# Rework of the DLRM tower's PSUM layout, pairwise interaction matmuls, one-hot pipeline, block size and work order

A Trainium2 kernel in raw Bass, reviewed for correctness before it was run.

## The reference

~~~python
import numpy as np
import jax
import jax.numpy as jnp
def _softmax(x, axis=-1):
    return jax.nn.softmax(x, axis=axis)
def _gelu(x):
    return jax.nn.gelu(x, approximate=True)
def _silu(x):
    return jax.nn.silu(x)
def _sigmoid(x):
    return jax.nn.sigmoid(x)
def _layernorm(x, axis=-1, eps=1e-05):
    m = jnp.mean(x, axis=axis, keepdims=True)
    v = jnp.var(x, axis=axis, keepdims=True)
    return (x - m) / jnp.sqrt(v + eps)
def _scatter_add(tgt, idx, src, axis=0):
    return tgt.at[idx].add(src)
def _segment_sum(src, seg, n):
    return jax.ops.segment_sum(src, seg, n)
kernel_name = 'mk_dlrm_tower_d1_rec_r8_6732dc'
def setup_inputs(seed: int=0):
    np.random.seed(seed)
    _w = jnp.asarray
    def _rec_inputs():
        import jax
        import jax.numpy as jnp
        _tk = jax.random.key(seed)
        ids = jnp.stack([jax.random.randint(jax.random.fold_in(_tk, 200 + f), (512,), 0, v, jnp.int32) for f, v in enumerate([1250, 1250, 1250, 12500, 125000, 1000, 1000, 1000, 1250, 12500, 1250, 1250, 1000, 1250, 1000, 1250, 1000, 1250, 1250, 12500, 1250, 1000, 1250, 1250, 1250, 1250])], axis=1)
        tbl_0 = 0.05 * jax.random.normal(jax.random.fold_in(_tk, 500 + 0), (1250, 128), jnp.float32)
        tbl_1 = 0.05 * jax.random.normal(jax.random.fold_in(_tk, 500 + 1), (1250, 128), jnp.float32)
        tbl_2 = 0.05 * jax.random.normal(jax.random.fold_in(_tk, 500 + 2), (1250, 128), jnp.float32)
        tbl_3 = 0.05 * jax.random.normal(jax.random.fold_in(_tk, 500 + 3), (12500, 128), jnp.float32)
        tbl_4 = 0.05 * jax.random.normal(jax.random.fold_in(_tk, 500 + 4), (125000, 128), jnp.float32)
        tbl_5 = 0.05 * jax.random.normal(jax.random.fold_in(_tk, 500 + 5), (1000, 128), jnp.float32)
        tbl_6 = 0.05 * jax.random.normal(jax.random.fold_in(_tk, 500 + 6), (1000, 128), jnp.float32)
        tbl_7 = 0.05 * jax.random.normal(jax.random.fold_in(_tk, 500 + 7), (1000, 128), jnp.float32)
        tbl_8 = 0.05 * jax.random.normal(jax.random.fold_in(_tk, 500 + 8), (1250, 128), jnp.float32)
        tbl_9 = 0.05 * jax.random.normal(jax.random.fold_in(_tk, 500 + 9), (12500, 128), jnp.float32)
        tbl_10 = 0.05 * jax.random.normal(jax.random.fold_in(_tk, 500 + 10), (1250, 128), jnp.float32)
        tbl_11 = 0.05 * jax.random.normal(jax.random.fold_in(_tk, 500 + 11), (1250, 128), jnp.float32)
        tbl_12 = 0.05 * jax.random.normal(jax.random.fold_in(_tk, 500 + 12), (1000, 128), jnp.float32)
        tbl_13 = 0.05 * jax.random.normal(jax.random.fold_in(_tk, 500 + 13), (1250, 128), jnp.float32)
        tbl_14 = 0.05 * jax.random.normal(jax.random.fold_in(_tk, 500 + 14), (1000, 128), jnp.float32)
        tbl_15 = 0.05 * jax.random.normal(jax.random.fold_in(_tk, 500 + 15), (1250, 128), jnp.float32)
        tbl_16 = 0.05 * jax.random.normal(jax.random.fold_in(_tk, 500 + 16), (1000, 128), jnp.float32)
        tbl_17 = 0.05 * jax.random.normal(jax.random.fold_in(_tk, 500 + 17), (1250, 128), jnp.float32)
        tbl_18 = 0.05 * jax.random.normal(jax.random.fold_in(_tk, 500 + 18), (1250, 128), jnp.float32)
        tbl_19 = 0.05 * jax.random.normal(jax.random.fold_in(_tk, 500 + 19), (12500, 128), jnp.float32)
        tbl_20 = 0.05 * jax.random.normal(jax.random.fold_in(_tk, 500 + 20), (1250, 128), jnp.float32)
        tbl_21 = 0.05 * jax.random.normal(jax.random.fold_in(_tk, 500 + 21), (1000, 128), jnp.float32)
        tbl_22 = 0.05 * jax.random.normal(jax.random.fold_in(_tk, 500 + 22), (1250, 128), jnp.float32)
        tbl_23 = 0.05 * jax.random.normal(jax.random.fold_in(_tk, 500 + 23), (1250, 128), jnp.float32)
        tbl_24 = 0.05 * jax.random.normal(jax.random.fold_in(_tk, 500 + 24), (1250, 128), jnp.float32)
        tbl_25 = 0.05 * jax.random.normal(jax.random.fold_in(_tk, 500 + 25), (1250, 128), jnp.float32)
        _rk = jax.random.fold_in(_tk, 7)
        r_dense_x = -0.000514642 + 1.00011 * jax.random.normal(jax.random.fold_in(_rk, 101), (512, 128), jnp.float32)
        W_top1 = 0.0456912 * jax.random.normal(jax.random.fold_in(_tk, 801), (479, 512), jnp.float32)
        W_top2 = 0.0441942 * jax.random.normal(jax.random.fold_in(_tk, 802), (512, 256), jnp.float32)
        W_top3 = 0.0625 * jax.random.normal(jax.random.fold_in(_tk, 803), (256, 1), jnp.float32)
        b_top1 = jnp.zeros((512,), jnp.float32)
        b_top2 = jnp.zeros((256,), jnp.float32)
        return (r_dense_x, ids, tbl_0, tbl_1, tbl_2, tbl_3, tbl_4, tbl_5, tbl_6, tbl_7, tbl_8, tbl_9, tbl_10, tbl_11, tbl_12, tbl_13, tbl_14, tbl_15, tbl_16, tbl_17, tbl_18, tbl_19, tbl_20, tbl_21, tbl_22, tbl_23, tbl_24, tbl_25, W_top1, b_top1, W_top2, b_top2, W_top3)
    r_dense_x, ids, tbl_0, tbl_1, tbl_2, tbl_3, tbl_4, tbl_5, tbl_6, tbl_7, tbl_8, tbl_9, tbl_10, tbl_11, tbl_12, tbl_13, tbl_14, tbl_15, tbl_16, tbl_17, tbl_18, tbl_19, tbl_20, tbl_21, tbl_22, tbl_23, tbl_24, tbl_25, W_top1, b_top1, W_top2, b_top2, W_top3 = _rec_inputs()
    def _L0_rec_setup():
        import jax, jax.numpy as jnp
        import numpy as np
        F = 26
        D = 128
        B = 2048
        _TRIU_I, _TRIU_J = np.triu_indices(F + 1, k=1)
        _TRIU_I = jnp.asarray(_TRIU_I)
        _TRIU_J = jnp.asarray(_TRIU_J)
        key = jax.random.key(seed)
        k1, k2 = jax.random.split(key)
        sparse_x = jax.random.normal(k1, (B, F, D), dtype=jnp.float32)
        dense_x = jax.random.normal(k2, (B, D), dtype=jnp.float32)
        return {'sparse_x': sparse_x, 'dense_x': dense_x}
    _L0_rec_all = _L0_rec_setup()
    _L0_rec_in = {k: v for k, v in _L0_rec_all.items() if k in ()}
    del _L0_rec_all
    return {'r_dense_x': r_dense_x, 'ids': ids, 'tbl_0': tbl_0, 'tbl_1': tbl_1, 'tbl_2': tbl_2, 'tbl_3': tbl_3, 'tbl_4': tbl_4, 'tbl_5': tbl_5, 'tbl_6': tbl_6, 'tbl_7': tbl_7, 'tbl_8': tbl_8, 'tbl_9': tbl_9, 'tbl_10': tbl_10, 'tbl_11': tbl_11, 'tbl_12': tbl_12, 'tbl_13': tbl_13, 'tbl_14': tbl_14, 'tbl_15': tbl_15, 'tbl_16': tbl_16, 'tbl_17': tbl_17, 'tbl_18': tbl_18, 'tbl_19': tbl_19, 'tbl_20': tbl_20, 'tbl_21': tbl_21, 'tbl_22': tbl_22, 'tbl_23': tbl_23, 'tbl_24': tbl_24, 'tbl_25': tbl_25, 'W_top1': W_top1, 'b_top1': b_top1, 'W_top2': W_top2, 'b_top2': b_top2, 'W_top3': W_top3}
def reference(r_dense_x, ids, tbl_0, tbl_1, tbl_2, tbl_3, tbl_4, tbl_5, tbl_6, tbl_7, tbl_8, tbl_9, tbl_10, tbl_11, tbl_12, tbl_13, tbl_14, tbl_15, tbl_16, tbl_17, tbl_18, tbl_19, tbl_20, tbl_21, tbl_22, tbl_23, tbl_24, tbl_25, W_top1, b_top1, W_top2, b_top2, W_top3):
    import jax
    import jax.numpy as jnp
    def _L0_rec_ref(sparse_x, dense_x):
        import jax, jax.numpy as jnp
        import numpy as np
        F = 26
        D = 128
        B = 2048
        _TRIU_I, _TRIU_J = np.triu_indices(F + 1, k=1)
        _TRIU_I = jnp.asarray(_TRIU_I)
        _TRIU_J = jnp.asarray(_TRIU_J)
        combined = jnp.concatenate([sparse_x, dense_x[:, None, :]], axis=1)
        interact = jnp.einsum('bfd,bgd->bfg', combined, combined)
        return interact[:, _TRIU_I, _TRIU_J]
    e = jnp.stack([tbl_0[ids[:, 0]], tbl_1[ids[:, 1]], tbl_2[ids[:, 2]], tbl_3[ids[:, 3]], tbl_4[ids[:, 4]], tbl_5[ids[:, 5]], tbl_6[ids[:, 6]], tbl_7[ids[:, 7]], tbl_8[ids[:, 8]], tbl_9[ids[:, 9]], tbl_10[ids[:, 10]], tbl_11[ids[:, 11]], tbl_12[ids[:, 12]], tbl_13[ids[:, 13]], tbl_14[ids[:, 14]], tbl_15[ids[:, 15]], tbl_16[ids[:, 16]], tbl_17[ids[:, 17]], tbl_18[ids[:, 18]], tbl_19[ids[:, 19]], tbl_20[ids[:, 20]], tbl_21[ids[:, 21]], tbl_22[ids[:, 22]], tbl_23[ids[:, 23]], tbl_24[ids[:, 24]], tbl_25[ids[:, 25]]], axis=1)
    z = _L0_rec_ref(e, r_dense_x)
    z = z.reshape(z.shape[0], -1)
    h = jnp.concatenate([z, r_dense_x], axis=1)
    h = jnp.maximum(h @ W_top1 + b_top1, 0.0)
    h = jnp.maximum(h @ W_top2 + b_top2, 0.0)
    y = h @ W_top3
    return y
_drawn_inputs = setup_inputs
def setup_inputs(seed=0):
    import zlib
    import numpy as np
    out = dict(_drawn_inputs(seed))
    spreads = {'b_top1': (0.0, 0.1), 'b_top2': (0.0, 0.1)}
    factors = {}
    for name, (base, spread) in spreads.items():
        noise = np.random.default_rng([zlib.crc32(name.encode()), seed]).standard_normal(out[name].shape)
        drawn = base * np.exp(spread * noise) if base else spread * noise
        out[name] = jnp.asarray(drawn.astype(out[name].dtype))
    for name, factor in factors.items():
        out[name] = (out[name] * factor).astype(out[name].dtype)
    return out
~~~

## The kernel before

This version passed the check below.

~~~python
import numpy as np
from contextlib import ExitStack
import concourse.bass as bass
from concourse import mybir
F32 = mybir.dt.float32
BF16 = mybir.dt.bfloat16
I32 = mybir.dt.int32
I16 = mybir.dt.int16
ALU = mybir.AluOpType
ACT = mybir.ActivationFunctionType
P = 128
B = 512
D = 128
FEATURES = 26
ROWS = [1250, 1250, 1250, 12500, 125000, 1000, 1000, 1000, 1250, 12500, 1250, 1250, 1000,
        1250, 1000, 1250, 1000, 1250, 1250, 12500, 1250, 1000, 1250, 1250, 1250, 1250]
ONEHOT = [5, 6, 7, 12, 14]
GATHERED = [f for f in range(FEATURES) if f not in ONEHOT]
NG, NH = len(GATHERED), len(ONEHOT)
SLOTS = NG + NH + 1
SLOT_FEATURE = GATHERED + ONEHOT + [FEATURES]
PAD = 32
VH = 1000
HC = 8
HP = VH // HC
PARTS = 3
SG = P // NG
NGATHER = -(-B // SG)
STEP_SAMPLES = 2 * SG
STEPS = -(-B // STEP_SAMPLES)
GROUP = 4
UNITS = -(-STEPS // 2)
CQ = 7
XROWS = PAD - SLOTS
H1, H2 = 512, 256
C1, C2 = H1 // P, H2 // P
BLOCK_STEPS = 10
BLOCKS = -(-STEPS // BLOCK_STEPS)
BN = BLOCK_STEPS * STEP_SAMPLES
G_RING = 14
G_SEMS = 8
H_RING = 3
def gather_samples(g):
    return min(SG, B - g * SG)
def step_samples(k):
    return min(STEP_SAMPLES, B - k * STEP_SAMPLES)
def step_gathers(k):
    return [g for g in (2 * k, 2 * k + 1) if g < NGATHER]
def block_samples(n):
    return min(BN, B - n * BN)
def block_units(n):
    return min((n + 1) * BLOCK_STEPS // 2, UNITS)
def columns(j):
    return min(CQ, SLOTS - j * CQ)
def tower(nc, table, gather_ids, gather_rows, hot_tables, hot_ids, x_t, x_rows, w1, b1, w2, b2, w3, out):
    with ExitStack() as ctx:
        def sb(name, shape, dt):
            return ctx.enter_context(nc.sbuf_tensor(name, shape, dt))
        def pb(name, shape, dt):
            return ctx.enter_context(nc.psum_tensor(name, shape, dt))
        def sem(name):
            return ctx.enter_context(nc.semaphore(name))
        ids_raw = sb("ids_raw", [SG * NG, NGATHER], I32)
        ids_rows = sb("ids_rows", [SG * NG, 2], F32)
        ids_clamped = sb("ids_clamped", [SG * NG, NGATHER], I32)
        row_ids = sb("row_ids", [SG * NG, NGATHER], I32)
        gathered = sb("gathered", [SG * NG, G_RING * 2, D], F32)
        identity = sb("identity", [P, P], F32)
        hot_raw = sb("hot_raw", [HP, NH, B], I32)
        hot_clamped = sb("hot_clamped", [HP, NH, B], I16)
        chunk_row_i = sb("chunk_row_i", [HP, HC], I32)
        chunk_row = sb("chunk_row", [HP, HC], F32)
        tab = sb("tab", [HP, NH, HC * D], F32)
        part = sb("part", [HP, H_RING, PARTS, HC * D], BF16)
        mask = sb("mask", [HP, H_RING, HC, B], BF16)
        x_sb = sb("x_sb", [D, B], F32)
        emb = sb("emb", [D, B, PAD], F32)
        z = sb("z", [P, CQ, B], F32)
        w1_sb = sb("w1_sb", [P, CQ, H1], F32)
        w2_sb = sb("w2_sb", [P, C1, H2], F32)
        w3_sb = sb("w3_sb", [P, C2], F32)
        b1_sb = sb("b1_sb", [P, C1], F32)
        b2_sb = sb("b2_sb", [P, C2], F32)
        h1 = sb("h1", [P, C1, BN], F32)
        h2 = sb("h2", [P, C2, BN], F32)
        y = sb("y", [1, B], F32)
        p_t = pb("p_t", [P, 2, 512], F32)
        p_z = pb("p_z", [P, 4, 512], F32)
        p_a = pb("p_a", [P, 512], F32)
        p_b = pb("p_b", [P, 512], F32)
        p_hot = [p_a, p_b]
        ids_in = sem("ids_in")
        hot_ids_in = [sem(f"hot_ids_in{e}") for e in range(NH)]
        tab_in = [sem(f"tab_in{e}") for e in range(NH)]
        x_in = sem("x_in")
        dense_in = sem("dense_in")
        iota_done = sem("iota_done")
        zeroed = sem("zeroed")
        identity_ready = sem("identity_ready")
        ids_step = sem("ids_step")
        ids_ready = sem("ids_ready")
        gather_in = [sem(f"gather_in{i}") for i in range(G_SEMS)]
        chunk_row_ready = sem("chunk_row_ready")
        hot_ids_ready = sem("hot_ids_ready")
        mask_ready = sem("mask_ready")
        high_ready = sem("high_ready")
        rest_ready = sem("rest_ready")
        mid_ready = sem("mid_ready")
        low_ready = sem("low_ready")
        hot_done = sem("hot_done")
        hot_copied = sem("hot_copied")
        pad_ready = sem("pad_ready")
        x_copied = sem("x_copied")
        t_done = sem("t_done")
        t_copied = sem("t_copied")
        inter_done = sem("inter_done")
        z_low_copied = sem("z_low_copied")
        z_high_copied = sem("z_high_copied")
        z_pad_ready = sem("z_pad_ready")
        l1_done = sem("l1_done")
        h1_ready = sem("h1_ready")
        l2_done = sem("l2_done")
        h2_ready = sem("h2_ready")
        l3_done = sem("l3_done")
        y_ready = sem("y_ready")
        out_done = sem("out_done")
        N_DENSE = 9
        def copy_interactions(copy, u, quadrants, signal):
            steps = [k for k in (2 * u, 2 * u + 1) if k < STEPS]
            groups = step_samples(steps[0]) // GROUP
            bank = 2 * (u % 2)
            for s in quadrants:
                src = p_z[32 * s:32 * s + SLOTS, bank:bank + len(steps), 0:groups * GROUP * SLOTS]
                src = src.rearrange("p k (g c) -> p k g c", g=groups)
                first = 2 * u * STEP_SAMPLES
                for j in range(4):
                    dst = z[32 * j:32 * j + SLOTS, 0:columns(j), first:first + len(steps) * groups * GROUP]
                    dst = dst.rearrange("p t (k g s) -> p k g t s", k=len(steps), s=GROUP)
                    c = s * SLOTS + j * CQ
                    last = copy(dst[:, :, :, :, s], src[:, :, :, c:c + columns(j)])
            last.then_inc(signal, 1)
        block = ctx.enter_context(nc.Block())
        @block.sync
        def _(sp):
            sp.dma_start(ids_raw[:], gather_ids).then_inc(ids_in, 16)
            for e in range(NH):
                sp.dma_start(tab[:, e, :], hot_tables[e]).then_inc(tab_in[e], 16)
            sp.wait_ge(t_done, 5)
            for j in range(4):
                n = columns(j)
                sp.dma_start(z[32 * j + SLOTS:32 * j + PAD, 0:n, :], x_rows[j, :, 0:n, :]).then_inc(dense_in, 16)
            sp.dma_start(w1_sb[:], w1).then_inc(dense_in, 16)
            sp.dma_start(w2_sb[:], w2).then_inc(dense_in, 16)
            sp.dma_start(w3_sb[:], w3).then_inc(dense_in, 16)
            sp.dma_start(b1_sb[:], b1).then_inc(dense_in, 16)
            sp.dma_start(b2_sb[:], b2).then_inc(dense_in, 16)
            sp.wait_ge(y_ready, BLOCKS)
            sp.dma_start(out, y[:]).then_inc(out_done, 16)
            sp.wait_ge(out_done, 16)
        @block.gpsimd
        def _(pool):
            nc.gpsimd.iota(chunk_row_i[:], [[1, HC]], base=0, channel_multiplier=HC).then_inc(iota_done, 1)
            nc.gpsimd.memset(identity[:], 0.0).then_inc(zeroed, 1)
            pool.wait_ge(zeroed, 1)
            nc.gpsimd.affine_select(out=identity[:], in_=identity[:], compare_op=ALU.not_equal, fill=1.0,
                                    base=0, pattern=[[-1, P]], channel_multiplier=1).then_inc(identity_ready, 1)
            pool.wait_ge(ids_ready, 1)
            for k in range(STEPS):
                if k >= G_SEMS:
                    pool.wait_ge(gather_in[k % G_SEMS], 32 * (k // G_SEMS))
                if k >= G_RING:
                    pool.wait_ge(t_done, k - G_RING + 1)
                for g in step_gathers(k):
                    rows = gather_samples(g) * NG
                    nc.gpsimd.indirect_dma_start(
                        gathered[0:rows, g % (2 * G_RING), :], None, table,
                        bass.IndirectOffsetOnAxis(row_ids[0:rows, g:g + 1], 0)).then_inc(gather_in[k % G_SEMS], 16)
        @block.vector
        def _(dve):
            dve.wait_ge(ids_in, 32)
            nc.vector.tensor_scalar(ids_clamped[:], ids_raw[:], 0.0, ids_rows[:, 0:1], ALU.max, ALU.min).then_inc(ids_step, 1)
            dve.wait_ge(ids_step, 1)
            nc.vector.tensor_scalar(row_ids[:], ids_clamped[:], ids_rows[:, 1:2], None, ALU.add).then_inc(ids_ready, 1)
            dve.wait_ge(iota_done, 1)
            nc.vector.tensor_copy(chunk_row[:], chunk_row_i[:]).then_inc(chunk_row_ready, 1)
            dve.wait_ge(chunk_row_ready, 1)
            for e in range(NH):
                dve.wait_ge(hot_ids_in[e], 16)
                nc.vector.tensor_scalar(hot_clamped[:, e, :], hot_raw[:, e, :], 0, VH - 1, ALU.max, ALU.min).then_inc(hot_ids_ready, 1)
                dve.wait_ge(hot_ids_ready, e + 1)
                if e >= H_RING:
                    dve.wait_ge(hot_done, e - H_RING + 1)
                for c in range(HC):
                    last = nc.vector.tensor_scalar(mask[:, e % H_RING, c, :], hot_clamped[:, e, :], chunk_row[:, c:c + 1],
                                                   None, ALU.is_equal)
                last.then_inc(mask_ready, 1)
                dve.wait_ge(high_ready, e + 1)
                nc.vector.tensor_tensor(tab[:, e, :], tab[:, e, :], part[:, e % H_RING, 0, :], ALU.subtract).then_inc(rest_ready, 1)
                dve.wait_ge(mid_ready, e + 1)
                nc.vector.tensor_tensor(part[:, e % H_RING, 2, :], tab[:, e, :], part[:, e % H_RING, 1, :], ALU.subtract).then_inc(low_ready, 1)
                if e == 0:
                    nc.vector.memset(z[96:128, CQ - 1, :], 0.0).then_inc(z_pad_ready, 1)
                    nc.vector.memset(emb[:, :, SLOTS:PAD], 0.0).then_inc(pad_ready, 1)
            def layer1_out(n):
                dve.wait_ge(l1_done, n + 1)
                if n >= 1:
                    dve.wait_ge(l2_done, n)
                size = block_samples(n)
                for c in range(C1):
                    last = nc.vector.tensor_scalar(h1[0:64, c, 0:size], p_a[0:64, c * BN:c * BN + size],
                                                   b1_sb[0:64, c:c + 1], 0.0, ALU.add, ALU.max)
                last.then_inc(h1_ready, 1)
            dve.wait_ge(dense_in, 16 * N_DENSE)
            n = 0
            for u in range(UNITS):
                dve.wait_ge(inter_done, u + 1)
                copy_interactions(nc.vector.tensor_copy, u, (0, 1), z_low_copied)
                if n < BLOCKS - 1 and u == block_units(n) + 1:
                    layer1_out(n)
                    n += 1
            layer1_out(BLOCKS - 1)
        @block.scalar
        def _(act):
            act.dma_start(ids_rows[:], gather_rows).then_inc(ids_in, 16)
            for e in range(NH):
                act.dma_start(hot_raw[:, e, :], hot_ids[:, e, :]).then_inc(hot_ids_in[e], 16)
            act.dma_start(x_sb[:], x_t).then_inc(x_in, 16)
            def cut(e):
                act.wait_ge(tab_in[e], 16)
                if e >= H_RING:
                    act.wait_ge(hot_done, e - H_RING + 1)
                nc.scalar.copy(part[:, e % H_RING, 0, :], tab[:, e, :]).then_inc(high_ready, 1)
                act.wait_ge(rest_ready, e + 1)
                nc.scalar.copy(part[:, e % H_RING, 1, :], tab[:, e, :]).then_inc(mid_ready, 1)
            def copy_hot(e):
                act.wait_ge(hot_done, e + 1)
                nc.scalar.copy(emb[:, :, NG + e], p_hot[e % 2][:]).then_inc(hot_copied, 1)
            def copy_t(k):
                act.wait_ge(t_done, k + 1)
                n = step_samples(k)
                first = k * STEP_SAMPLES
                nc.scalar.copy(emb[:, first:first + n, 0:NG],
                               p_t[:, k % 2, 0:n * NG].rearrange("p (n f) -> p n f", f=NG)).then_inc(t_copied, 1)
            def layer1_out(n):
                act.wait_ge(l1_done, n + 1)
                if n >= 1:
                    act.wait_ge(l2_done, n)
                size = block_samples(n)
                for c in range(C1):
                    last = nc.scalar.activation(h1[64:128, c, 0:size], p_a[64:128, c * BN:c * BN + size],
                                                ACT.Relu, bias=b1_sb[64:128, c:c + 1])
                last.then_inc(h1_ready, 1)
            def layer2_out(n):
                act.wait_ge(l2_done, n + 1)
                if n >= 1:
                    act.wait_ge(l3_done, n)
                size = block_samples(n)
                for c in range(C2):
                    last = nc.scalar.activation(h2[:, c, 0:size], p_b[:, c * BN:c * BN + size],
                                                ACT.Relu, bias=b2_sb[:, c:c + 1])
                last.then_inc(h2_ready, 1)
            def layer3_out(n):
                act.wait_ge(l3_done, n + 1)
                size = block_samples(n)
                nc.scalar.copy(y[:, n * BN:n * BN + size], p_b[0:1, C2 * BN:C2 * BN + size]).then_inc(y_ready, 1)
            for e in range(H_RING):
                cut(e)
            act.wait_ge(x_in, 16)
            nc.scalar.copy(emb[:, :, SLOTS - 1], x_sb[:]).then_inc(x_copied, 1)
            for what, i in ORDER:
                if what == "hot":
                    copy_hot(i)
                    if i + H_RING < NH:
                        cut(i + H_RING)
                if what == "transpose":
                    copy_t(i)
                if what == "interact" and (i % 2 == 1 or i == STEPS - 1):
                    if i == 1:
                        act.wait_ge(dense_in, 16 * N_DENSE)
                    u = i // 2
                    act.wait_ge(inter_done, u + 1)
                    copy_interactions(nc.scalar.copy, u, (2, 3), z_high_copied)
                if what == "layer1":
                    layer1_out(i)
                if what == "layer2":
                    layer2_out(i)
                if what == "layer3":
                    layer3_out(i)
        @block.tensor
        def _(pe):
            def one_hot(e):
                if e >= 2:
                    pe.wait_ge(hot_copied, e - 1)
                pe.wait_ge(mask_ready, e + 1)
                for i, ready in enumerate((high_ready, mid_ready, low_ready)):
                    pe.wait_ge(ready, e + 1)
                    for c in range(HC):
                        last = nc.tensor.matmul(p_hot[e % 2][:], part[:, e % H_RING, i, c * D:(c + 1) * D], mask[:, e % H_RING, c, :],
                                                start=(i == 0 and c == 0), stop=(i == PARTS - 1 and c == HC - 1))
                last.then_inc(hot_done, 1)
            def transpose(k):
                if k == 0:
                    pe.wait_ge(identity_ready, 1)
                pe.wait_ge(gather_in[k % G_SEMS], 16 * len(step_gathers(k)) + 32 * (k // G_SEMS))
                if k >= 2:
                    pe.wait_ge(t_copied, k - 1)
                at = 0
                for g in step_gathers(k):
                    rows = gather_samples(g) * NG
                    last = nc.tensor.transpose(p_t[:, k % 2, at:at + rows], gathered[0:rows, g % (2 * G_RING), :],
                                               identity[0:rows, 0:rows])
                    at += rows
                last.then_inc(t_done, 1)
            def interact(k):
                if k == 0:
                    pe.wait_ge(hot_copied, NH)
                    pe.wait_ge(pad_ready, 1)
                    pe.wait_ge(x_copied, 1)
                if k % 2 == 0 and k >= 4:
                    pe.wait_ge(z_low_copied, k // 2 - 1)
                    pe.wait_ge(z_high_copied, k // 2 - 1)
                pe.wait_ge(t_copied, k + 1)
                for g in range(step_samples(k) // GROUP):
                    first = k * STEP_SAMPLES + g * GROUP
                    w = GROUP * SLOTS
                    last = nc.tensor.matmul(p_z[:, k % 4, g * w:(g + 1) * w], emb[:, first:first + GROUP, :],
                                            emb[:, first:first + GROUP, 0:SLOTS], start=True, stop=True)
                if k % 2 == 1 or k == STEPS - 1:
                    last.then_inc(inter_done, 1)
            def layer1(n):
                pe.wait_ge(z_low_copied, block_units(n))
                pe.wait_ge(z_high_copied, block_units(n))
                if n == 0:
                    pe.wait_ge(dense_in, 16 * N_DENSE)
                    pe.wait_ge(z_pad_ready, 1)
                else:
                    pe.wait_ge(h1_ready, 2 * n)
                size = block_samples(n)
                for c in range(C1):
                    for t in range(CQ):
                        last = nc.tensor.matmul(p_a[:, c * BN:c * BN + size], w1_sb[:, t, c * P:(c + 1) * P],
                                                z[:, t, n * BN:n * BN + size], start=(t == 0), stop=(t == CQ - 1))
                last.then_inc(l1_done, 1)
            def layer2(n):
                pe.wait_ge(h1_ready, 2 * (n + 1))
                if n >= 1:
                    pe.wait_ge(y_ready, n)
                size = block_samples(n)
                for m in range(C2):
                    for c in range(C1):
                        last = nc.tensor.matmul(p_b[:, m * BN:m * BN + size], w2_sb[:, c, m * P:(m + 1) * P],
                                                h1[:, c, 0:size], start=(c == 0), stop=(c == C1 - 1))
                last.then_inc(l2_done, 1)
            def layer3(n):
                pe.wait_ge(h2_ready, n + 1)
                size = block_samples(n)
                for c in range(C2):
                    last = nc.tensor.matmul(p_b[0:1, C2 * BN:C2 * BN + size], w3_sb[:, c:c + 1], h2[:, c, 0:size],
                                            start=(c == 0), stop=(c == C2 - 1))
                last.then_inc(l3_done, 1)
            for what, i in ORDER:
                if what == "hot":
                    one_hot(i)
                if what == "transpose":
                    transpose(i)
                if what == "interact":
                    interact(i)
                if what == "layer1":
                    layer1(i)
                if what == "layer2":
                    layer2(i)
                if what == "layer3":
                    layer3(i)
def order():
    todo = []
    ahead = [1, 3, 6, 8, 11]
    t = 0
    for e in range(NH):
        todo.append(("hot", e))
        while t < ahead[e]:
            todo.append(("transpose", t))
            t += 1
    n1 = n2 = n3 = 0
    for k in range(STEPS):
        while t < min(k + 2, STEPS):
            todo.append(("transpose", t))
            t += 1
        todo.append(("interact", k))
        if n3 < n2:
            todo.append(("layer3", n3))
            n3 += 1
        elif n2 < n1:
            todo.append(("layer2", n2))
            n2 += 1
        elif n1 < BLOCKS - 1 and k >= 2 * block_units(n1) + 2:
            todo.append(("layer1", n1))
            n1 += 1
    while n3 < BLOCKS:
        if n3 < n2:
            todo.append(("layer3", n3))
            n3 += 1
        elif n2 < n1:
            todo.append(("layer2", n2))
            n2 += 1
        else:
            todo.append(("layer1", n1))
            n1 += 1
    return todo
ORDER = order()
def kernel(**inputs):
    import concourse.bacc as bacc
    from concourse.bass_utils import run_bass_kernel_spmd as run
    a = {name: np.asarray(v) for name, v in inputs.items()}
    ids = a["ids"]
    table = np.concatenate([a[f"tbl_{f}"] for f in GATHERED])
    padded = np.zeros((NGATHER * SG, NG), ids.dtype)
    padded[:B] = ids[:, GATHERED]
    gather_ids = padded.reshape(NGATHER, SG * NG).T
    rows = [ROWS[f] for f in GATHERED]
    first = [sum(rows[:i]) for i in range(NG)]
    gather_rows = np.array([[r - 1, s] for r, s in zip(rows, first)] * SG, np.float32)
    hot_tables = np.stack([a[f"tbl_{f}"].reshape(HP, HC * D) for f in ONEHOT])
    hot_ids = ids[:, ONEHOT].T
    x = a["r_dense_x"]
    w1 = np.zeros((4, PAD, CQ, H1), np.float32)
    x_rows = np.zeros((4, XROWS, CQ, B), np.float32)
    pair = {}
    for i in range(FEATURES + 1):
        for j in range(i + 1, FEATURES + 1):
            pair[i, j] = len(pair)
    for q in range(1, SLOTS):
        for p in range(q):
            w1[q // CQ, p, q % CQ] = a["W_top1"][pair[tuple(sorted((SLOT_FEATURE[p], SLOT_FEATURE[q])))]]
    for d in range(D):
        c, r = divmod(d, XROWS)
        w1[c // CQ, SLOTS + r, c % CQ] = a["W_top1"][len(pair) + d]
        x_rows[c // CQ, r, c % CQ] = x[:, d]
    arrays = {
        "table": table,
        "gather_ids": gather_ids,
        "gather_rows": gather_rows,
        "hot_tables": hot_tables,
        "hot_ids": hot_ids.reshape(1, NH * B),
        "x_t": x.T,
        "x_rows": x_rows,
        "w1": w1.reshape(P, CQ, H1),
        "b1": a["b_top1"].reshape(C1, P).T,
        "w2": a["W_top2"].reshape(C1, P, H2).transpose(1, 0, 2),
        "b2": a["b_top2"].reshape(C2, P).T,
        "w3": a["W_top3"].reshape(C2, P).T,
    }
    arrays = {f"in_{name}": np.ascontiguousarray(v) for name, v in arrays.items()}
    nc = bacc.Bacc("TRN2", target_bir_lowering=False, num_devices=1)
    args = {name[3:]: nc.dram_tensor(name, v.shape, mybir.dt.from_np(v.dtype), kind="ExternalInput").ap()
            for name, v in arrays.items()}
    args["hot_ids"] = args["hot_ids"].rearrange("o (e b) -> (o e) b", e=NH).partition_broadcast(HP)
    out = nc.dram_tensor("out_y", (1, B), F32, kind="ExternalOutput").ap()
    tower(nc, out=out, **args)
    result = run(nc, [arrays], core_ids=[0]).results[0]["out_y"]
    return result.reshape(B, 1)
~~~

## The change

The interaction step now multiplies two samples at a time into a 64-partition half of PSUM, so fewer useless cross-sample products are computed and one bank holds a two-step unit. The freed banks give layer 1 two banks and give layers 2 and 3 one bank each, with blocks of 192 samples. The one-hot stage is software-pipelined: each table keeps its own split parts, and masks and cuts for later tables overlap the current matmuls. A small timing model now generates the shared work order that TensorE, ScalarE and VectorE all follow.

~~~diff
--- before.py
+++ after.py
@@ -28,19 +28,20 @@
 NGATHER = -(-B // SG)
 STEP_SAMPLES = 2 * SG
 STEPS = -(-B // STEP_SAMPLES)
 GROUP = 4
+PAIR = 2
 UNITS = -(-STEPS // 2)
 CQ = 7
 XROWS = PAD - SLOTS
 H1, H2 = 512, 256
 C1, C2 = H1 // P, H2 // P
-BLOCK_STEPS = 10
+BLOCK_STEPS = 16
 BLOCKS = -(-STEPS // BLOCK_STEPS)
 BN = BLOCK_STEPS * STEP_SAMPLES
-G_RING = 14
+G_RING = 12
 G_SEMS = 8
-H_RING = 3
+H_RING = 2
 def gather_samples(g):
     return min(SG, B - g * SG)
 def step_samples(k):
     return min(STEP_SAMPLES, B - k * STEP_SAMPLES)
@@ -70,9 +71,9 @@
         hot_clamped = sb("hot_clamped", [HP, NH, B], I16)
         chunk_row_i = sb("chunk_row_i", [HP, HC], I32)
         chunk_row = sb("chunk_row", [HP, HC], F32)
         tab = sb("tab", [HP, NH, HC * D], F32)
-        part = sb("part", [HP, H_RING, PARTS, HC * D], BF16)
+        part = sb("part", [HP, NH, PARTS, HC * D], BF16)
         mask = sb("mask", [HP, H_RING, HC, B], BF16)
         x_sb = sb("x_sb", [D, B], F32)
         emb = sb("emb", [D, B, PAD], F32)
         z = sb("z", [P, CQ, B], F32)
@@ -84,12 +85,12 @@
         h1 = sb("h1", [P, C1, BN], F32)
         h2 = sb("h2", [P, C2, BN], F32)
         y = sb("y", [1, B], F32)
         p_t = pb("p_t", [P, 2, 512], F32)
-        p_z = pb("p_z", [P, 4, 512], F32)
-        p_a = pb("p_a", [P, 512], F32)
-        p_b = pb("p_b", [P, 512], F32)
-        p_hot = [p_a, p_b]
+        p_z = pb("p_z", [P, 2, 512], F32)
+        p_1 = pb("p_1", [P, 2, 512], F32)
+        p_2 = pb("p_2", [P, 512], F32)
+        p_3 = pb("p_3", [P, 512], F32)
         ids_in = sem("ids_in")
         hot_ids_in = [sem(f"hot_ids_in{e}") for e in range(NH)]
         tab_in = [sem(f"tab_in{e}") for e in range(NH)]
         x_in = sem("x_in")
@@ -126,19 +127,17 @@
         out_done = sem("out_done")
         N_DENSE = 9
         def copy_interactions(copy, u, quadrants, signal):
             steps = [k for k in (2 * u, 2 * u + 1) if k < STEPS]
-            groups = step_samples(steps[0]) // GROUP
-            bank = 2 * (u % 2)
+            count = sum(step_samples(k) for k in steps) // GROUP
+            first = 2 * u * STEP_SAMPLES
             for s in quadrants:
-                src = p_z[32 * s:32 * s + SLOTS, bank:bank + len(steps), 0:groups * GROUP * SLOTS]
-                src = src.rearrange("p k (g c) -> p k g c", g=groups)
-                first = 2 * u * STEP_SAMPLES
+                src = p_z[32 * s:32 * s + SLOTS, u % 2, 0:count * PAIR * SLOTS].rearrange("p (g c) -> p g c", g=count)
                 for j in range(4):
-                    dst = z[32 * j:32 * j + SLOTS, 0:columns(j), first:first + len(steps) * groups * GROUP]
-                    dst = dst.rearrange("p t (k g s) -> p k g t s", k=len(steps), s=GROUP)
-                    c = s * SLOTS + j * CQ
-                    last = copy(dst[:, :, :, :, s], src[:, :, :, c:c + columns(j)])
+                    dst = z[32 * j:32 * j + SLOTS, 0:columns(j), first:first + count * GROUP]
+                    dst = dst.rearrange("p t (g s) -> p g t s", s=GROUP)
+                    c = (s % PAIR) * SLOTS + j * CQ
+                    last = copy(dst[:, :, :, s], src[:, :, c:c + columns(j)])
             last.then_inc(signal, 1)
         block = ctx.enter_context(nc.Block())
         @block.sync
         def _(sp):
@@ -183,9 +182,9 @@
             nc.vector.tensor_scalar(row_ids[:], ids_clamped[:], ids_rows[:, 1:2], None, ALU.add).then_inc(ids_ready, 1)
             dve.wait_ge(iota_done, 1)
             nc.vector.tensor_copy(chunk_row[:], chunk_row_i[:]).then_inc(chunk_row_ready, 1)
             dve.wait_ge(chunk_row_ready, 1)
-            for e in range(NH):
+            def make_mask(e):
                 dve.wait_ge(hot_ids_in[e], 16)
                 nc.vector.tensor_scalar(hot_clamped[:, e, :], hot_raw[:, e, :], 0, VH - 1, ALU.max, ALU.min).then_inc(hot_ids_ready, 1)
                 dve.wait_ge(hot_ids_ready, e + 1)
                 if e >= H_RING:
@@ -193,86 +192,97 @@
                 for c in range(HC):
                     last = nc.vector.tensor_scalar(mask[:, e % H_RING, c, :], hot_clamped[:, e, :], chunk_row[:, c:c + 1],
                                                    None, ALU.is_equal)
                 last.then_inc(mask_ready, 1)
+            def make_rest(e):
                 dve.wait_ge(high_ready, e + 1)
-                nc.vector.tensor_tensor(tab[:, e, :], tab[:, e, :], part[:, e % H_RING, 0, :], ALU.subtract).then_inc(rest_ready, 1)
+                nc.vector.tensor_tensor(tab[:, e, :], tab[:, e, :], part[:, e, 0, :], ALU.subtract).then_inc(rest_ready, 1)
+            def make_low(e):
                 dve.wait_ge(mid_ready, e + 1)
-                nc.vector.tensor_tensor(part[:, e % H_RING, 2, :], tab[:, e, :], part[:, e % H_RING, 1, :], ALU.subtract).then_inc(low_ready, 1)
-                if e == 0:
-                    nc.vector.memset(z[96:128, CQ - 1, :], 0.0).then_inc(z_pad_ready, 1)
-                    nc.vector.memset(emb[:, :, SLOTS:PAD], 0.0).then_inc(pad_ready, 1)
+                nc.vector.tensor_tensor(part[:, e, 2, :], tab[:, e, :], part[:, e, 1, :], ALU.subtract).then_inc(low_ready, 1)
+            make_mask(0)
+            for e in range(NH):
+                make_rest(e)
+                if e + 1 < NH:
+                    make_mask(e + 1)
+                make_low(e)
+            nc.vector.memset(z[96:128, CQ - 1, :], 0.0).then_inc(z_pad_ready, 1)
+            nc.vector.memset(emb[:, :, SLOTS:PAD], 0.0).then_inc(pad_ready, 1)
             def layer1_out(n):
-                dve.wait_ge(l1_done, n + 1)
                 if n >= 1:
                     dve.wait_ge(l2_done, n)
                 size = block_samples(n)
                 for c in range(C1):
-                    last = nc.vector.tensor_scalar(h1[0:64, c, 0:size], p_a[0:64, c * BN:c * BN + size],
+                    if c % 2 == 0:
+                        dve.wait_ge(l1_done, 2 * n + c // 2 + 1)
+                    at = c % 2 * BN
+                    last = nc.vector.tensor_scalar(h1[0:64, c, 0:size], p_1[0:64, c // 2, at:at + size],
                                                    b1_sb[0:64, c:c + 1], 0.0, ALU.add, ALU.max)
                 last.then_inc(h1_ready, 1)
             dve.wait_ge(dense_in, 16 * N_DENSE)
-            n = 0
-            for u in range(UNITS):
-                dve.wait_ge(inter_done, u + 1)
-                copy_interactions(nc.vector.tensor_copy, u, (0, 1), z_low_copied)
-                if n < BLOCKS - 1 and u == block_units(n) + 1:
-                    layer1_out(n)
-                    n += 1
-            layer1_out(BLOCKS - 1)
+            for what, i in ORDER:
+                if what == "interact" and (i % 2 == 1 or i == STEPS - 1):
+                    dve.wait_ge(inter_done, i // 2 + 1)
+                    copy_interactions(nc.vector.tensor_copy, i // 2, (0, 1), z_low_copied)
+                if what == "layer1":
+                    layer1_out(i)
         @block.scalar
         def _(act):
             act.dma_start(ids_rows[:], gather_rows).then_inc(ids_in, 16)
             for e in range(NH):
                 act.dma_start(hot_raw[:, e, :], hot_ids[:, e, :]).then_inc(hot_ids_in[e], 16)
             act.dma_start(x_sb[:], x_t).then_inc(x_in, 16)
-            def cut(e):
+            def cut_high(e):
                 act.wait_ge(tab_in[e], 16)
-                if e >= H_RING:
-                    act.wait_ge(hot_done, e - H_RING + 1)
-                nc.scalar.copy(part[:, e % H_RING, 0, :], tab[:, e, :]).then_inc(high_ready, 1)
+                nc.scalar.copy(part[:, e, 0, :], tab[:, e, :]).then_inc(high_ready, 1)
+            def cut_mid(e):
                 act.wait_ge(rest_ready, e + 1)
-                nc.scalar.copy(part[:, e % H_RING, 1, :], tab[:, e, :]).then_inc(mid_ready, 1)
+                nc.scalar.copy(part[:, e, 1, :], tab[:, e, :]).then_inc(mid_ready, 1)
             def copy_hot(e):
                 act.wait_ge(hot_done, e + 1)
-                nc.scalar.copy(emb[:, :, NG + e], p_hot[e % 2][:]).then_inc(hot_copied, 1)
+                nc.scalar.copy(emb[:, :, NG + e], p_1[:, e % 2, :]).then_inc(hot_copied, 1)
             def copy_t(k):
                 act.wait_ge(t_done, k + 1)
                 n = step_samples(k)
                 first = k * STEP_SAMPLES
                 nc.scalar.copy(emb[:, first:first + n, 0:NG],
                                p_t[:, k % 2, 0:n * NG].rearrange("p (n f) -> p n f", f=NG)).then_inc(t_copied, 1)
             def layer1_out(n):
-                act.wait_ge(l1_done, n + 1)
                 if n >= 1:
                     act.wait_ge(l2_done, n)
                 size = block_samples(n)
                 for c in range(C1):
-                    last = nc.scalar.activation(h1[64:128, c, 0:size], p_a[64:128, c * BN:c * BN + size],
+                    if c % 2 == 0:
+                        act.wait_ge(l1_done, 2 * n + c // 2 + 1)
+                    at = c % 2 * BN
+                    last = nc.scalar.activation(h1[64:128, c, 0:size], p_1[64:128, c // 2, at:at + size],
                                                 ACT.Relu, bias=b1_sb[64:128, c:c + 1])
                 last.then_inc(h1_ready, 1)
             def layer2_out(n):
                 act.wait_ge(l2_done, n + 1)
                 if n >= 1:
                     act.wait_ge(l3_done, n)
                 size = block_samples(n)
                 for c in range(C2):
-                    last = nc.scalar.activation(h2[:, c, 0:size], p_b[:, c * BN:c * BN + size],
+                    last = nc.scalar.activation(h2[:, c, 0:size], p_2[:, c * BN:c * BN + size],
                                                 ACT.Relu, bias=b2_sb[:, c:c + 1])
                 last.then_inc(h2_ready, 1)
             def layer3_out(n):
                 act.wait_ge(l3_done, n + 1)
                 size = block_samples(n)
-                nc.scalar.copy(y[:, n * BN:n * BN + size], p_b[0:1, C2 * BN:C2 * BN + size]).then_inc(y_ready, 1)
-            for e in range(H_RING):
-                cut(e)
+                nc.scalar.copy(y[:, n * BN:n * BN + size], p_3[0:1, 0:size]).then_inc(y_ready, 1)
+            cut_high(0)
+            cut_high(1)
+            cut_mid(0)
             act.wait_ge(x_in, 16)
             nc.scalar.copy(emb[:, :, SLOTS - 1], x_sb[:]).then_inc(x_copied, 1)
             for what, i in ORDER:
                 if what == "hot":
+                    if i + 2 < NH:
+                        cut_high(i + 2)
+                    if i + 1 < NH:
+                        cut_mid(i + 1)
                     copy_hot(i)
-                    if i + H_RING < NH:
-                        cut(i + H_RING)
                 if what == "transpose":
                     copy_t(i)
                 if what == "interact" and (i % 2 == 1 or i == STEPS - 1):
                     if i == 1:
@@ -294,9 +304,9 @@
                 pe.wait_ge(mask_ready, e + 1)
                 for i, ready in enumerate((high_ready, mid_ready, low_ready)):
                     pe.wait_ge(ready, e + 1)
                     for c in range(HC):
-                        last = nc.tensor.matmul(p_hot[e % 2][:], part[:, e % H_RING, i, c * D:(c + 1) * D], mask[:, e % H_RING, c, :],
+                        last = nc.tensor.matmul(p_1[:, e % 2, :], part[:, e, i, c * D:(c + 1) * D], mask[:, e % H_RING, c, :],
                                                 start=(i == 0 and c == 0), stop=(i == PARTS - 1 and c == HC - 1))
                 last.then_inc(hot_done, 1)
             def transpose(k):
                 if k == 0:
@@ -319,13 +329,16 @@
                 if k % 2 == 0 and k >= 4:
                     pe.wait_ge(z_low_copied, k // 2 - 1)
                     pe.wait_ge(z_high_copied, k // 2 - 1)
                 pe.wait_ge(t_copied, k + 1)
+                w = PAIR * SLOTS
                 for g in range(step_samples(k) // GROUP):
-                    first = k * STEP_SAMPLES + g * GROUP
-                    w = GROUP * SLOTS
-                    last = nc.tensor.matmul(p_z[:, k % 4, g * w:(g + 1) * w], emb[:, first:first + GROUP, :],
-                                            emb[:, first:first + GROUP, 0:SLOTS], start=True, stop=True)
+                    at = (k % 2 * (STEP_SAMPLES // GROUP) + g) * w
+                    for half in range(2):
+                        first = k * STEP_SAMPLES + g * GROUP + half * PAIR
+                        last = nc.tensor.matmul(p_z[64 * half:64 * half + 64, k // 2 % 2, at:at + w],
+                                                emb[:, first:first + PAIR, :], emb[:, first:first + PAIR, 0:SLOTS],
+                                                start=True, stop=True)
                 if k % 2 == 1 or k == STEPS - 1:
                     last.then_inc(inter_done, 1)
             def layer1(n):
                 pe.wait_ge(z_low_copied, block_units(n))
@@ -336,27 +349,31 @@
                 else:
                     pe.wait_ge(h1_ready, 2 * n)
                 size = block_samples(n)
                 for c in range(C1):
+                    at = c % 2 * BN
                     for t in range(CQ):
-                        last = nc.tensor.matmul(p_a[:, c * BN:c * BN + size], w1_sb[:, t, c * P:(c + 1) * P],
+                        last = nc.tensor.matmul(p_1[:, c // 2, at:at + size], w1_sb[:, t, c * P:(c + 1) * P],
                                                 z[:, t, n * BN:n * BN + size], start=(t == 0), stop=(t == CQ - 1))
-                last.then_inc(l1_done, 1)
+                    if c % 2 == 1:
+                        last.then_inc(l1_done, 1)
             def layer2(n):
                 pe.wait_ge(h1_ready, 2 * (n + 1))
                 if n >= 1:
-                    pe.wait_ge(y_ready, n)
+                    pe.wait_ge(h2_ready, n)
                 size = block_samples(n)
                 for m in range(C2):
                     for c in range(C1):
-                        last = nc.tensor.matmul(p_b[:, m * BN:m * BN + size], w2_sb[:, c, m * P:(m + 1) * P],
+                        last = nc.tensor.matmul(p_2[:, m * BN:m * BN + size], w2_sb[:, c, m * P:(m + 1) * P],
                                                 h1[:, c, 0:size], start=(c == 0), stop=(c == C1 - 1))
                 last.then_inc(l2_done, 1)
             def layer3(n):
                 pe.wait_ge(h2_ready, n + 1)
+                if n >= 1:
+                    pe.wait_ge(y_ready, n)
                 size = block_samples(n)
                 for c in range(C2):
-                    last = nc.tensor.matmul(p_b[0:1, C2 * BN:C2 * BN + size], w3_sb[:, c:c + 1], h2[:, c, 0:size],
+                    last = nc.tensor.matmul(p_3[0:1, 0:size], w3_sb[:, c:c + 1], h2[:, c, 0:size],
                                             start=(c == 0), stop=(c == C2 - 1))
                 last.then_inc(l3_done, 1)
             for what, i in ORDER:
                 if what == "hot":
@@ -371,42 +388,38 @@
                     layer2(i)
                 if what == "layer3":
                     layer3(i)
 def order():
+    now = START
+    done = {}
     todo = []
-    ahead = [1, 3, 6, 8, 11]
-    t = 0
-    for e in range(NH):
-        todo.append(("hot", e))
-        while t < ahead[e]:
-            todo.append(("transpose", t))
-            t += 1
-    n1 = n2 = n3 = 0
-    for k in range(STEPS):
-        while t < min(k + 2, STEPS):
-            todo.append(("transpose", t))
-            t += 1
-        todo.append(("interact", k))
-        if n3 < n2:
-            todo.append(("layer3", n3))
-            n3 += 1
-        elif n2 < n1:
-            todo.append(("layer2", n2))
-            n2 += 1
-        elif n1 < BLOCKS - 1 and k >= 2 * block_units(n1) + 2:
-            todo.append(("layer1", n1))
-            n1 += 1
-    while n3 < BLOCKS:
-        if n3 < n2:
-            todo.append(("layer3", n3))
-            n3 += 1
-        elif n2 < n1:
-            todo.append(("layer2", n2))
-            n2 += 1
-        else:
-            todo.append(("layer1", n1))
-            n1 += 1
+    next_of = dict.fromkeys(TIMES, 0)
+    last = {"transpose": STEPS, "interact": STEPS, "hot": NH, "layer1": BLOCKS, "layer2": BLOCKS, "layer3": BLOCKS}
+    def at(what, i):
+        never = float("inf")
+        if what == "transpose":
+            return GATHER_START + GATHER_STEP * (i + 1)
+        if what == "hot":
+            return START
+        if what == "interact":
+            return max(done.get(("transpose", i), never), done.get(("hot", NH - 1), never)) + COPY
+        if what == "layer1":
+            return done.get(("interact", min(2 * block_units(i), STEPS) - 1), never) + 2 * COPY
+        return done.get(("layer1" if what == "layer2" else "layer2", i), never) + 2 * COPY
+    while any(next_of[w] < last[w] for w in last):
+        open_work = [(w, next_of[w]) for w in TIMES if next_of[w] < last[w]]
+        ready = [x for x in open_work if at(*x) <= now]
+        if not ready:
+            now = min(at(*x) for x in open_work)
+            continue
+        what, i = ready[0]
+        now += TIMES[what]
+        done[what, i] = now
+        next_of[what] += 1
+        todo.append((what, i))
     return todo
+START, GATHER_START, GATHER_STEP, COPY = 6.0, 5.2, 2.08, 0.7
+TIMES = {"transpose": 0.25, "layer3": 0.5, "layer2": 2.6, "layer1": 9.0, "interact": 0.42, "hot": 5.2}
 ORDER = order()
 def kernel(**inputs):
     import concourse.bacc as bacc
     from concourse.bass_utils import run_bass_kernel_spmd as run
~~~

## The check

The check is the build for the chip, then a run in the instruction-level simulator with its race detector on. The run must end, and the outputs must be finite and agree with the reference within bounds. The ways it can end:

A. it passes
B. a data race: two accesses to the same memory (SBUF, PSUM or DRAM) that nothing orders, a PSUM bank conflict among them
C. a semaphore race: a wait that different increments can meet, or an increment or clear that is not ordered with a wait and can change what the wait sees
D. deadlock or hang: instructions wait on each other for ever, whether the build finds the cycle, the simulator stops, or the run times out
E. NaN or inf turns up in an output or on the way
F. wrong values: finite, but they differ from the reference by more than the check allows
G. a read of memory that was never written or still holds another tile's data, or an access out of bounds
H. the build refuses the kernel: no space, an operand or instruction that the hardware rules do not allow, or a check of the builder such as low-precision accumulation
I. the chip stops the program with an error

## The review, before the run

**Sizes.** SLOTS=27, STEPS=43 (the last step has 8 samples), UNITS=22, BN=192, BLOCKS=3. SBUF comes to about 203.9 KB per partition: emb 65536, part 30720, tab 20480, mask 16384, gathered 12288 and the rest. The Trainium skill's page "SBUF — State Buffer" leaves about 208 KiB (212992 bytes). PSUM is 2+2+2+1+1 = 8 banks.

**Interaction layout.** One bank holds 2·3·54 = 324 columns, under 512. Sample s of a group lands at partition 64·(s//2)+32·(s%2) = 32s and column offset `(s % PAIR) * SLOTS`. That is what `copy_interactions` reads. Groups run 0..5 across the two steps, so `first + 4g + s` is the right sample. Unit 21 has only step 42, count=2, and reads 108 written columns. Every matmul is `start=True, stop=True`, so clearing bits in a shared bank loses nothing.

**p_z reuse.** Unit u uses bank u%2. TensorE waits `z_low_copied` and `z_high_copied` ≥ u-1, so unit u-2 has been read by both engines. VectorE reads quadrants 0–1 and ScalarE 2–3, so there is no shared bank × quadrant.

**p_1.** One-hot e uses bank e%2 and waits `hot_copied` ≥ e-1. Layer 1 comes after interact(0), which waits `hot_copied` = 5. `l1_done` rises twice per block; the waits are 2n+1 for c=0 and 2n+2 for c=2, so bank 0 is read while bank 1 fills. Block n+1 waits `h1_ready` ≥ 2(n+1). Neither reader can add its next increment before that block's layer 1 runs, so the count is unambiguous.

**p_2, p_3, h1, h2.**
- Layer 2 waits `h2_ready` ≥ n, so p_2 has been evacuated.
- Layer 3 waits `y_ready` ≥ n, so p_3 has been evacuated.
- h1 is protected by `l2_done` ≥ n and h2 by `l3_done` ≥ n.

**One-hot pipeline.** `part` no longer has a ring. Mask slot e%2 waits `hot_done` ≥ e-1. VectorE runs rest(e), mask(e+1), low(e). mask(e+1) needs one_hot(e-1), which needs low(e-1), already issued. ScalarE issues cut_high(i+2) and cut_mid(i+1) before copy_hot(i). cut_mid(i+1) needs rest(i+1), which depends only on earlier work. All five tables trace through without a cycle. The in-place tab update is ordered by `high_ready`, and `make_low` gets its own earlier write through rest_ready → mid_ready.

**Work order.** Running the model by hand gives:
- hot0, t0–2, hot1, t3–4, hot2, t5–7, hot3, t8–10, hot4, t11–13, then interact 0.
- Interact 15 precedes layer1(0), with interacts 16–17 in between. layer2(0) and layer3(0) follow long before layer1(1), which must wait for interact 31, paced by gathers. Block 2 behaves the same way.

Each TensorE wait therefore names work earlier in ORDER, and each copy waits on a TensorE item at or before its own place. layer2(n-1) precedes layer1(n), so the `l2_done` wait cannot lock. The `t_done` ≥ 5 that releases the dense loads arrives before interact 0, so the `dense_in` waits are met.

**Gather ring.** Slot g % 24 is guarded by `t_done` ≥ k-11. Each semaphore gets 32 per use, and the previous use is waited for. Every step, including 42, has two gathers.

**Initialisation.** The later memsets still precede `pad_ready` and `z_pad_ready`, which interact(0) and layer1(0) wait on. `z[96:128, 6]` does not overlap the DMA into `z[123:128, 0:6]`. All 32 slots of emb are written before use.

**Numerics.** Same fp32 products and the same bf16 three-way split. Only the block boundaries move.

**Least trusted.** The fp32 matmul into `p_z[64 * half:64 * half + 64, ...]` relies on a column tile at 64 chosen from the output's start partition. The skill page "TensorE: Matmul & The Clock Gate" allows starts at 0/32/64/96 and says matmuls complete in program order, so the single `inter_done` on the last one covers both halves. M=64 at column 64 fits.

A 86%, B 4%, C 1%, D 3%, E 1%, F 2%, G 1%, H 2%, I 0%.

Forecast: A.

## The result

The version passed the check.

## Why

The run passed. No earlier try or ablation of this change is shown, so the account below is read from code. Every slip named is not run.

**Interaction layout.** The writer uses `p_z[64 * half:64 * half + 64, k // 2 % 2, at:at + w]` with `w = PAIR * SLOTS` = 54. Each matmul covers two samples, so sample s lands at partition 32s and column offset 27·(s mod 2). The reader uses `c = (s % PAIR) * SLOTS + j * CQ`, which matches. The earlier `c = s * SLOTS + j * CQ` would start quadrant 2 at column 54, past the 54-wide group.

**Bank reuse in p_z.** A unit now fills one bank, at most 6·54 = 324 of 512 columns. The bank is reused two units later. The wait `pe.wait_ge(z_low_copied, k // 2 - 1)` and its `z_high_copied` twin on even k order the new writes after both readers of unit k//2 - 2. The two readers take quadrants 0–1 and 2–3.

**Layer 1 counts.** `if c % 2 == 1:` gives two increments per block. The readers wait `2 * n + c // 2 + 1`, that is 2n+1 for bank 0 and 2n+2 for bank 1. Keeping the old `l1_done, n + 1` in block 0 would let the c=2 read start after c=1, while TensorE writes that bank.

**VectorE on the shared order.** Working the model by hand gives this order: interact 17, layer1(0), transposes 18–22, interact 18, layer2(0), and interact 19 later. With `for what, i in ORDER:` VectorE runs `layer1_out(0)` right after unit 8's copy.

The old test `u == block_units(n) + 1` would put `layer1_out(0)` after the copy of unit 9, which waits for interact 19. TensorE meets layer2(0) first, and it waits for `h1_ready` ≥ 2, half of which VectorE supplies. TensorE would wait for VectorE, and VectorE for an interact queued behind layer2(0): a deadlock.

**One-hot pipeline.** `part` has a slot per table, so dropping the `hot_done` wait from the cuts is sound. `mask` has two slots; `make_mask(e)` waits for `hot_done` ≥ e-1. On VectorE, mask(e+1) stands before low(e) and needs one_hot(e-1), whose last input low(e-1) was issued earlier. With a one-slot mask ring, mask(e+1) would need one_hot(e), which needs low(e) behind it on the same engine, and would hang.

**PSUM handover.** `p_1` serves the one-hot stage and then layer 1. `pe.wait_ge(hot_copied, NH)` in interact(0) precedes layer1(0) in the order. p_2 is guarded by `h2_ready` ≥ n and p_3 by `y_ready` ≥ n.

**Space.** The tensors sum to about 203.9 thousand bytes per partition against the roughly 212,992 the review cites. Keeping both `G_RING = 14` and `H_RING = 3` would add 2048 + 8192 and exceed that.

The evidence does not settle whether the version is faster, how close the values come to the bounds, or whether each wait is strictly needed.

## On a chip

A simulator pass does not show that the two column halves of one p_z bank, and the two engines reading different quadrants of one bank, behave on silicon. The Trainium skill's page "PSUM — Partial Sum Buffer" supports both uses, with different-quadrant accesses measured clean on trn2. Nothing shown runs this kernel on a chip, and the constants in `TIMES` are not checked against one.

## The review in hindsight

The review was right. What decided it was working out the generated order by hand and then checking each wait against that order, for example "Interact 15 precedes layer1(0), with interacts 16–17 in between". With three engines walking one computed list, a deadlock could hide in that list, which the code does not print and which has to be worked out from the model. The one-hot loop on VectorE stands outside the list and was traced separately.

The second deciding step was following sample s to "partition 64·(s//2)+32·(s%2) = 32s" and matching the reader's column offset, which closed the wrong-value risk of the new layout. The `l1_done` count was also set out per bank rather than per block.

One part is thin: "Block 2 behaves the same way" is stated without its numbers. The claim holds, since layer1(2) waits in the model for interact 42, which the gathers place well after layer3(1). The place named as least trusted, the 64-partition output at column 64, built and ran correctly in the simulator.

## What to carry to other kernels

When several engines replay one generated work list, work the list out and check that what meets each wait stands no later in the list than the wait does, and trace separately any work that stands outside the list. An engine left on its own hand-written schedule is the first suspect.
When one matmul is split into smaller ones inside a bank, recompute partition, column and bank for writer and reader together.
When a completion signal is split into several increments, recount every wait on it per trip.
When a ring is shortened or removed, recheck both its reuse wait and the memory total.
